# A change to a kernel

A Trainium2 kernel in raw Bass for eight cores. Each change is traced through the code before it is run; then its result is given, and at the end why.

## The inputs

From the reference program:

~~~python
kernel_name = 'mk_seq_postln_d1_jaxref_1024_9dcb24'
def setup_inputs(seed: int = 0):
    np.random.seed(seed)
    _w = jnp.asarray
    def _L0_attn_setup():
        import jax, jax.numpy as jnp
        import numpy as np
        B, S, D = (4, 2048, 1024)
        key = jax.random.key(seed)
        k1, k2 = jax.random.split(key)
        x = jax.random.normal(k1, (B, S, D), dtype=jnp.float32)
        W = jax.random.normal(k2, (2 * D, D), dtype=jnp.float32) * 0.02
        return {'x': x, 'W': W}
    _L0_attn_in = _L0_attn_setup()
    def _L0_ffn_setup():
        import jax, jax.numpy as jnp
        import numpy as np
        DIM = 1024
        def _reference_tuple_inner(x, W_r, W_k, W_v, mu_r, mu_k):
            B, T, C = x.shape
            x_prev = jnp.concatenate([jnp.zeros((B, 1, C), x.dtype), x[:, :-1, :]], axis=1)
            xr = mu_r * x + (1.0 - mu_r) * x_prev
            xk = mu_k * x + (1.0 - mu_k) * x_prev
            r = jax.nn.sigmoid(jnp.einsum('btc,dc->btd', xr, W_r))
            k = jnp.einsum('btc,dc->btd', xk, W_k)
            k_act = jnp.square(jax.nn.relu(k))
            out = r * jnp.einsum('btc,dc->btd', k_act, W_v)
            new_state = x[:, -1, :]
            return (out, new_state)
        key = jax.random.key(seed)
        ks = jax.random.split(key, 6)
        B, T, C = (8, 2048, DIM)
        x = jax.random.normal(ks[0], (B, T, C), dtype=jnp.float32)
        s = 1.0 / np.sqrt(C)
        W_r = jax.random.uniform(ks[1], (C, C), jnp.float32, -s, s)
        W_k = jax.random.uniform(ks[2], (C, C), jnp.float32, -s, s)
        W_v = jax.random.uniform(ks[3], (C, C), jnp.float32, -s, s)
        mu_r = jax.random.uniform(ks[4], (C,), jnp.float32)
        mu_k = jax.random.uniform(ks[5], (C,), jnp.float32)
        return {'x': x, 'W_r': W_r, 'W_k': W_k, 'W_v': W_v, 'mu_r': mu_r, 'mu_k': mu_k}
    _L0_ffn_in = _L0_ffn_setup()
    _d = {
        "L0_attn_x": _L0_attn_in["x"],
        "L0_attn_W": _L0_attn_in["W"],
        "L0_ffn_W_r": _L0_ffn_in["W_r"],
        "L0_ffn_W_k": _L0_ffn_in["W_k"],
        "L0_ffn_W_v": _L0_ffn_in["W_v"],
        "L0_ffn_mu_r": _L0_ffn_in["mu_r"],
        "L0_ffn_mu_k": _L0_ffn_in["mu_k"],
    }
    _x0 = _d["L0_attn_x"]
    _d["L0_attn_x"] = jax.random.normal(jax.random.fold_in(jax.random.key(seed), 1), (8, 2048, 1024), dtype=_x0.dtype)
    del _x0
    return _d
~~~

## The kernel

This version passes the check below. Parts that the changes do not touch are left out, as marked.

~~~python
import contextlib
import itertools
import numpy as np
import concourse.bass as bass
import concourse.mybir as mybir
# ... lines 6 to 11 stand in the diff
S, D = 2048, 1024
NCH = D // 128
NQ = S // 128
EPS = 1e-5
BASE = 16_416
KB = 1024
NST = 5
NROW = 6
STG_B = 513 * 4 + 12
ORDER = [15, 3, 14, 2, 13, 1, 0, 12, 11, 10, 9, 8, 7, 6, 5, 4]
LAST = ORDER[-1]
POS = {q: p for p, q in enumerate(ORDER)}
def build_program():
    nc = bass.Bass("TRN2", target_bir_lowering=False)
    def din(name, shape):
        return nc.dram_tensor(name, shape, F32, kind="ExternalInput").ap()
# ... lines 28 to 35 left out
    x1t_d = nc.dram_tensor("x1t", [D, S + 128], F32, kind="Internal").ap()
    wc_d = nc.dram_tensor("wc", [3, 2, 7, 512, 512], BF16, kind="Internal").ap()
    ka_d = nc.dram_tensor("ka", [D, S], F32, kind="Internal").ap()
    r_d = nc.dram_tensor("r", [S, D], F32, kind="Internal").ap()
    def at(name, shape, dt, off):
        return nc.alloc_sbuf_tensor_at(name, shape, dt, offset=BASE + off, align_bytes=4).ap()
    def hilo(name, n, w, off):
        hi = at(name + "H", [128, n * w], BF16, off).rearrange("p (c w) -> p c w", w=w)
        lo = at(name + "L", [128, n * w], BF16, off + 2 * n * w).rearrange("p (c w) -> p c w", w=w)
        return hi, lo
    oA, oB, oC, oD, oE, oF, oG = 0, 32 * KB, 64 * KB, 96 * KB, 128 * KB, 160 * KB, 176 * KB
    oST = 192 * KB
    oX = oST + NST * STG_B
    oM = oX + 4 * KB
    K = [hilo("K0", 8, 512, oA), hilo("K1", 8, 512, oB), hilo("K2", 8, 512, oC), hilo("K3", 8, 512, oE)]
    V = [hilo("V0", 4, 1024, oA + 16 * KB), hilo("V1", 4, 1024, oB + 16 * KB),
         hilo("V2", 4, 1024, oC + 16 * KB), hilo("V3", 4, 1024, oF)]
    WK, WV = hilo("WK", 8, 1024, oD), hilo("WV", 8, 1024, oE)
    XP = [hilo("XP0", 8, 512, oF), hilo("XP1", 8, 512, oG), hilo("XP2", 8, 512, oF), hilo("XP3", 8, 512, oG)]
    XQ = [hilo("XQ0", 8, 512, oE + 16 * KB), hilo("XQ1", 8, 512, oE),
          hilo("XQ2", 8, 512, oE + 16 * KB), XP[3]]
    STG = [at(f"STG{i}", [128, 513], F32, oST + i * STG_B) for i in range(NST)]
    PROB = at("PROB", [128, 2048], F32, oD)
    PROBS = at("PROBS", [128, 512], F32, oD + 28 * KB)
# ... lines 60 to 70 stand in the diff
    def slots(name, offs):
        return [at(f"{name}{m}", [128, 4096], BF16, o).rearrange("p (h c w) -> p h c w", h=2, w=512)
                for m, o in enumerate(offs)]
    WA = slots("WA", [oE + 16 * KB, oE + 24 * KB, oG + 8 * KB, oF + 8 * KB, oF, oC, oG])
    WB = slots("WB", [oA, oA + 8 * KB, oD + 16 * KB, oA + 24 * KB, oA + 16 * KB, oB + 24 * KB, oD + 8 * KB])
    W = [WA, WB, WA]
    AC = [[(seven(f"AC{b}{p}H", 256, o), seven(f"AC{b}{p}L", 256, o + 3584)) for p, o in enumerate(offs)]
          for b, offs in enumerate([[oD + 24 * KB, oC + 8 * KB, oC + 15 * KB, oC + 22 * KB],
                                    [oE, oE + 7 * KB, oB + 8 * KB, oB + 15 * KB]])]
    TP = [at(f"TP{i}", [128, 1024], F32, o) for i, o in enumerate([oD + 4 * KB, oB, oB + 4 * KB])]
    SU = [at(f"SU{i}", [128, 1024], F32, o) for i, o in enumerate([oX, oD])]
    SN = [at(f"SN{i}", [128, 512], F32, o) for i, o in enumerate([oE + 14 * KB, oC + 29 * KB, oD + 4 * KB])]
    OUT = [at(f"OUT{i}", [128, 512], F32, o) for i, o in enumerate([oD + 6 * KB, oB + 22 * KB, oST + 4 * STG_B])]
    RR = [at(f"RR{i}", [128, 1024], F32, oA + o * KB) for i, o in enumerate([0, 4, 24, 28, 8, 12])]
    X1 = [at(f"X1_{i}", [128, 1024], F32, o)
          for i, o in enumerate([oA + 16 * KB, oA + 20 * KB, oB + 24 * KB, oB + 28 * KB, oD + 8 * KB, oD + 12 * KB])]
    IDN = at("IDN", [128, 128], F32, oM)
    MASK = at("MASK", [128, 128], F32, oM + 512)
    MUR = at("MUR", [128, NCH], F32, oM + 1024)
    MUK = at("MUK", [128, NCH], F32, oM + 1056)
    NEGM = [at(f"NEGM{i}", [128, 1], F32, oM + 1088 + 4 * i) for i in range(3)]
    MX4 = at("MX4", [128, 4], F32, oM + 1104)
    Z4 = [at(f"Z4_{i}", [128, 4], F32, oM + (1120, 1336, 1352)[i]) for i in range(3)]
    ZC = at("ZC", [128, 1], F32, oM + 1136)
    RZ = [at(f"RZ{i}", [128, 1], F32, oM + 1140 + 4 * i) for i in range(2)]
    BN = at("BN", [128, 12], F32, oM + 1152)
    MV = [at(f"MV{i}", [128, 2], F32, oM + 1200 + 8 * i) for i in range(2)]
    VE = [at(f"VE{i}", [128, 1], F32, oM + 1216 + 4 * i) for i in range(2)]
    RS = [at(f"RS{i}", [128, 1], F32, oM + 1224 + 4 * i) for i in range(2)]
    NEGH = at("NEGH", [128, 1], F32, oM + 1232)
    CONST0 = nc.alloc_sbuf_tensor_at("CONST0", [128, 1], F32, offset=BASE + oM + 1236, align_bytes=4)
    nc.const_aps.register(F32, 0.0, CONST0.ap())
    NM = [at(f"NM{i}", [128, 1], F32, oM + 1240 + 4 * i) for i in range(2)]
    NB = [at(f"NB{i}", [128, 1], F32, oM + 1248 + 4 * i) for i in range(2)]
    SM = [at(f"SM{i}", [128, 1], F32, oM + 1256 + 4 * i) for i in range(2)]
    SQ = [at(f"SQ{i}", [128, 1], F32, oM + 1264 + 4 * i) for i in range(2)]
    MUR1 = at("MUR1", [128, NCH], F32, oM + 1272)
    MUK1 = at("MUK1", [128, NCH], F32, oM + 1304)
    ZERO = at("ZERO", [128, 512], F32, oX)
    PS = [nc.alloc_psum_tensor(f"ps{i}", [128, 512], F32).ap() for i in range(8)]
    stack = contextlib.ExitStack()
    def sem(name):
        return stack.enter_context(nc.semaphore(name))
    ld_c = sem("ld_c")
    ld_st = [sem(f"ld_st{i}") for i in range(NST)]
    ld_z, st_x1, st_xt = ([sem(f"{n}{i}") for i in range(2)] for n in ("ld_z", "st_x1", "st_xt"))
    st_zero = sem("st_zero")
    st_w = {o: sem(f"st_w{o // KB}") for o in sorted(set(UNIT_AT))}
    ld_w = [sem(f"ld_w{i}") for i in range(3)]
# ... lines 120 to 125 stand in the diff
    pe_m = {m: sem(f"pe_m{m}") for m in range(1, 8)}
    v_step, v_st, v_p, v_pt = sem("v_step"), sem("v_st"), sem("v_p"), sem("v_pt")
    v_negm, v_z, v_var, v_x1 = sem("v_negm"), sem("v_z"), sem("v_var"), sem("v_x1")
    v_ut, v_w, v_mx, v_ac = sem("v_ut"), sem("v_w"), sem("v_mx"), sem("v_ac")
    v_c = {k: sem(f"v_c{k}") for k in (11, 22, 21, 12)}
    v_u = {k: sem(f"v_u{k}") for k in (2, 3, 4)}
    v_last = sem("v_last")
    v_rm, v_y, v_init = sem("v_rm"), sem("v_y"), sem("v_init")
    a_st, a_p, a_pt, a_exp, a_xt = sem("a_st"), sem("a_p"), sem("a_pt"), sem("a_exp"), sem("a_xt")
    a_w, a_mx, a_ac, a_u1, a_y = sem("a_w"), sem("a_mx"), sem("a_ac"), sem("a_u1"), sem("a_y")
# ... lines 136 to 142 stand in the diff
        c = slice(h * 512, (h + 1) * 512)
        return "st", d[cc * 128:(cc + 1) * 128, c], w[0][:, cc, c], w[1][:, cc, c]
    CH = []
    N = {}
    def add(name, items):
        N[name] = (len(CH), len(CH) + len(items))
        CH.extend(items)
    def unit(u):
        d, p = (fk_d, fr_d, fv_d)[u // 4], u % 4
        add(f"u{u}", [("w", d[c * 128:(c + 1) * 128, h * 512:(h + 1) * 512], u) for c in (p, p + 4) for h in range(2)])
    def mixed(x):
        tt, p = 3 - x % 16 // 4, x % 4
        add(f"m{x}", [("m", x1t_d[c * 128:(c + 1) * 128, tt * 512 + 127:tt * 512 + 640], 2 * x + e)
                      for e, c in enumerate((p + 4, p))])
# ... lines 157 to 180 stand in the diff
        last[i] = n
    def landed(wait, n):
        wait(ld_st[PLACE[n]], 16 * NTH[n])
    n_plain = list(itertools.accumulate(1 if c[0] == "st" else 0 for c in CH))
    def plain(n):
# ... lines 186 to 192 stand in the diff
        return ("V" if (j >= 2) != (tt == 3) else "K"), j % 2, tt
    def G(q):
        return q // 4 + 1
    def first(q):
        return sum(G(p) for p in ORDER[:POS[q]])
    def wid(q, g):
        return min(512, (q + 1) * 128 - g * 512)
    def before(q):
        return ORDER[POS[q] - 1] if POS[q] > 0 else None
    def after(q):
        return ORDER[POS[q] + 1] if POS[q] < 15 else None
    FIRST = [(15, 0), (15, 1), (15, 2), (15, 3), (3, 0)]
    SCORES = {15: [(14, 0), (14, 1)], 3: [(14, 2), (14, 3), (2, 0)], 14: [(13, 0), (13, 1)],
              2: [(13, 2), (13, 3), (1, 0), (0, 0)], 13: [(12, 0), (12, 1)], 1: [(12, 2), (12, 3)],
              0: [(11, 0)], 12: [(11, 1), (11, 2)], LAST: []}
    for q in range(11, LAST, -1):
        SCORES[q] = [(q - 1, g) for g in range(G(q - 1))]
    def ended(blocks):
        return [c for c, g in blocks if g == G(c) - 1]
    def place(q, g):
        w = wid(q, g)
        return PS[g][:, 0:w] if q > 3 else PS[5][:, 0:w] if q == 0 else PS[4][:, 0:w]
# ... lines 215 to 217 left out
    def there(q, g):
        if q == 0:
            return 2
        p = before(q)
        while p is not None and (G(p) <= g or (p > 3) != (q > 3)):
            p = before(p)
        return p
    def stored(wait, units):
        for u in units:
            wait(st_w[UNIT_AT[u]], 32 * UNIT_AT[:u + 1].count(UNIT_AT[u]))
    PTI, NPT, OLDPT, PHI, OLDPH, lastt, lasth = [], [], [], [], [], {}, {}
    for k in range(40):
        i = k % 3 if k < first(11) else k % 2
        j = k % 2 if k < first(7) else 2
        PTI.append(i)
        OLDPT.append(lastt.get(i))
        NPT.append(1 if OLDPT[k] is None else NPT[OLDPT[k]] + 1)
        PHI.append(j)
        OLDPH.append(lasth.get(j))
        lastt[i], lasth[j] = k, k
    def turned(wait, k):
        wait(ld_pt[PTI[k]], 16 * NPT[k])
    def at_once(q):
# ... lines 241 to 248 stand in the diff
        return (3 - n % 8 // 2) * 512
    PROD = {1: (2, 0), 2: (0, 1), 3: (6, 2), 4: (1, 6), 5: (3, 3), 6: (4, 4), 7: (5, 5)}
    ORDER_P = (1, 2, 6, 7, 5, 4, 3)
    QUARTERS = [(i, j, u) for u in range(2) for i, j in ((0, 0), (1, 1), (1, 0), (0, 1))]
    BANKS = (0, 1, 2, 3, 6, 7)
    BANKS8 = (4, 5, 2, 3, 6, 7, 0, 1)
    def bank(n, k):
        t = 7 * n + ORDER_P.index(k)
        return PS[BANKS[t % 6] if t < 14 else BANKS8[(t - 14) % 8]]
# ... lines 258 to 260 left out
    def product_read(wait, n, k):
        if k == 1:
            wait(a_u1, n + 1)
        elif k in (6, 7, 5):
# ... lines 265 to 273 left out
    def pair_free(wait, x):
        if x >= 6:
            wait(v_ac, 2 * (x - 1))
        elif x >= 4:
            wait(pe_s, 40)
        elif x > 0:
            wait(v_ac, 2 * x)
        else:
            wait(v_pt, first(8) + 3)
    def sync_program(sy):
        def store_unit(u):
            sy.wait_ge(v_w, u + 1)
            o, p = unit_out(u), u % 4
            for h in range(2):
                dst = wc_d[u // 4, h, :, p * 128:(p + 1) * 128, :].rearrange("m p w -> p m w")
                sy.dma_start(out=dst, in_=o[h]).then_inc(st_w[UNIT_AT[u]], 16)
        def load(n):
            if OLD[n] is not None:
# ... lines 292 to 296 left out
                else:
                    sy.wait_ge(v_w, old[2] + 1)
            dst = STG[PLACE[n]] if CH[n][0] == "m" else STG[PLACE[n]][:, 0:512]
            sy.dma_start(out=dst, in_=CH[n][1]).then_inc(ld_st[PLACE[n]], 16)
            if OLD[n] is not None and CH[OLD[n]][0] == "w" and OLD[n] + 1 == N[f"u{CH[OLD[n]][2]}"][1]:
                store_unit(CH[OLD[n]][2])
        def load_half(s, m, h, done):
            src = wc_d[s, h, m, :, :].rearrange("(c p) w -> p c w", p=128)
            sy.dma_start(out=W[s][m][:, h], in_=src).then_inc(done, 16)
        def load_slot(s, m, done):
            for h in range(2):
                load_half(s, m, h, done)
# ... lines 309 to 319 left out
        def store_out(o):
            b, (i, j, u) = o // 8, QUARTERS[o % 8]
            t0 = tokens(2 * b) + i * 256
            if b < 4:
                sy.wait_ge(a_ka, o + 1)
                r0 = j * 512 + u * 256
                dst = ka_d[r0:r0 + 256, t0:t0 + 256].rearrange("(t p) s -> p t s", p=128)
                sy.dma_start(out=dst, in_=OUT[o % 3].rearrange("p (t s) -> p t s", s=256)).then_inc(st_o[o % 3], 16)
            else:
                sy.wait_ge(a_sig, o - 32 + 1)
                dst = r_d[t0 + u * 128:t0 + u * 128 + 128, j * 512:(j + 1) * 512]
                sy.dma_start(out=dst, in_=OUT[o % 3]).then_inc(st_o[o % 3], 16)
# ... lines 332 to 353 left out
        for n in range(12):
            load(n)
        sy.dma_start(out=IDN, in_=ident_d).then_inc(ld_c, 16)
# ... lines 357 to 363 stand in the diff
            sy.wait_ge(v_pt, k + 1)
            if OLDPT[k] is not None:
# ... lines 366 to 410 stand in the diff
        for x in (5, 6, 7):
            load_unit(x)
        for b in range(12):
            s = b // 4
            for u in range(2):
                y, t = 4 * b + 4 + 2 * u, 2 * (b - 8) + u
                def refill(y):
                    x = y + 4 if y + 4 < 32 else y + 2
                    if 32 <= x < 48 or y + 4 < 32:
                        if x == 8:
                            for i in range(2):
                                sy.wait_ge(st_xt[i], 16 * 16)
# ... lines 423 to 425 left out
                def store(k):
                    store_out(8 * b + k)
                    if k in (0, 2, 3, 5, 6) and b % 4 < 3:
                        i = 5 * (b % 4) + (0, 2, 3, 5, 6).index(k)
                        if i == 0 and b == 0:
                            sy.wait_ge(pe_pv, 40)
                            sy.wait_ge(pe_s, 40)
                        elif i == 0:
                            sy.wait_ge(pe_m[3], 8)
                        elif i == 10 and b == 2:
# ... lines 436 to 471 left out
    def gpsimd_program(gp):
        done = [0]
        def step(ins):
            ins.then_inc(g_step, 1)
            done[0] += 1
# ... lines 477 to 482 stand in the diff
                if m >= 18:
                    gp.wait_ge(a_y, m - 17)
                step(gp.tensor_scalar(VE[m % 2], SQ[m % 2], 1.0 / D, EPS, op0=ALU.mult, op1=ALU.add))
            else:
                gp.wait_ge(v_var, m + 1 if m < 16 else 17)
            gp.tensor_tensor(RS[m % 2], VE[m % 2], NEGH, op=ALU.pow).then_inc(g_rs, 1)
            if 16 <= m < 31:
                gp.wait_ge(g_rs, m + 1)
                gp.tensor_tensor(NB[m % 2], NM[m % 2], RS[m % 2], op=ALU.mult).then_inc(g_nb, 1)
        def sums(x):
            if x < 32:
                gp.wait_ge(v_mx, 2 * x + 2)
            else:
                gp.wait_ge(ld_t[x % 2], 32 * ((x - 32) // 2 + 1))
            if x < 5:
# ... lines 498 to 504 stand in the diff
                gp.wait_ge(v_ac, 2 * (x - 1))
            a12, a22, a11, a21 = (tp(x)[:, k * 256:(k + 1) * 256] for k in range(4))
            s1, s2, s3, s4 = (su(x)[:, k * 256:(k + 1) * 256] for k in range(4))
            step(gp.tensor_tensor(s1, a21, a22, op=ALU.add))
            gp.tensor_tensor(s3, a11, a21, op=ALU.subtract)
            step(gp.tensor_tensor(s2, s1, a11, op=ALU.subtract))
            gp.tensor_tensor(s4, a12, s2, op=ALU.subtract).then_inc(g_s, 1)
        adds = [0]
        def residual(b, k):
# ... lines 514 to 516 left out
            gp.wait_ge(ld_x1[g % NROW], 16 * (g // NROW + 1))
            adds[0] += 1
            gp.wait_ge(v_rm, adds[0])
            gp.tensor_tensor(X1[g % NROW][:, c], X1[g % NROW][:, c], RR[g % NROW][:, c], op=ALU.add).then_inc(g_add, 1)
        gp.wait_ge(pe_p, 8)
        gp.memset(ZERO, 0.0).then_inc(g_zero, 1)
        gp.wait_ge(g_zero, 1)
        for i in range(2):
            dst = x1t_d[i * 512:(i + 1) * 512, 0:128].rearrange("(c p) s -> p c s", p=128)
            gp.dma_start(out=dst, in_=ZERO.rearrange("p (c s) -> p c s", s=128)).then_inc(st_zero, 16)
        gp.wait_ge(v_init, 1)
        gp.wait_ge(pe_p, 64)
        load_z(ORDER[0])
        load_z(ORDER[1])
        for m, q in enumerate(ORDER):
            x = MIXES[after(q)] if after(q) in MIXES else None
            rstd(m)
            if q == LAST:
                sums(4)
# ... lines 536 to 547 stand in the diff
        for x in range(6, 37):
            sums(x)
        for t in range(8):
# ... lines 551 to 565 left out
    def tensor_program(te):
        def triple(out, a, b, at_first, at_last):
            te.matmul(out, a[0], b[0], start=at_first, stop=False)
            te.matmul(out, a[0], b[1], start=False, stop=False)
            return te.matmul(out, a[1], b[0], start=False, stop=at_last)
        def staged(n):
            te.wait_ge(v_st, plain(n))
        for cc in range(NCH):
            staged(3 * cc + 1)
            for j in range(8):
# ... lines 576 to 578 left out
                mm = triple(PS[j], (WK[0][:, cc, c], WK[1][:, cc, c]),
                            (XP[0][0][:, cc, :], XP[0][1][:, cc, :]), cc == 0, cc == NCH - 1)
                if cc == NCH - 1:
                    mm.then_inc(pe_p, 1)
        for ss in range(2, 16):
            kind, h, tt = proj(ss)
            for cc in range(NCH):
                if ss < 4:
                    staged(N["wv"][0] + 8 * (ss - 2) + cc)
                elif ss % 4 == 0:
                    staged(N[f"x{tt}"][0] + cc)
                for j in range(4):
                    if cc == 0:
                        te.wait_ge(v_p, 4 * (ss - 2) + j + 1)
# ... lines 593 to 600 left out
                    mm = triple(PS[(ss % 2) * 4 + j], a, b, cc == 0, cc == NCH - 1)
                    if cc == NCH - 1:
                        mm.then_inc(pe_p, 1)
        def scores(blocks):
            for q, g in blocks:
                if (q, g) in ((11, 0), (7, 0), (3, 0)):
                    staged(N[{11: "xq2", 7: "xq1b", 3: "xq0"}[q]][1] - 1)
                x = XQ[q // 4]
                c = slice((q % 4) * 128, (q % 4 + 1) * 128)
                w, p = wid(q, g), there(q, g)
                if p is not None:
                    te.wait_ge(a_exp, first(p) + g + 1)
                elif q == 15 and g < 3:
# ... lines 614 to 621 stand in the diff
                mm.then_inc(pe_s, 1)
# ... lines 623 to 641 stand in the diff
            m, w = PROD[k]
            turn = 7 * n + ORDER_P.index(k)
            ps = bank(n, k)
            if 0 in parts:
                if k == 1 and n in (0, 8, 16):
                    te.wait_ge(ld_w[s], 32 * (5 if s == 0 else 7))
                elif k == 6 and u == 0:
                    te.wait_ge(v_ac, 8 * b + 8)
                elif k == 4 and n == 0:
                    te.wait_ge(ld_wg, 32 * 2)
                if turn < 4:
                    te.wait_ge(a_exp, 40)
                elif turn < 6:
                    te.wait_ge(v_z, 16)
                elif turn in (14, 15):
                    te.wait_ge(a_xt, 32)
                else:
                    old = turn - (6 if turn < 14 else 8)
                    product_read(te.wait_ge, old // 7, ORDER_P[old % 7])
            ac = AC[b % 2]
            for t in range(2 if s == 0 else 1):
                for p in parts:
                    if k in (1, 2) and u == 0 and t == 0:
                        te.wait_ge(v_ac, 8 * b + 2 * p + 1)
                    if s == 0:
                        c = slice((2 * u + t) * 128, (2 * u + t + 1) * 128)
                        mm = triple(ps[:, t * 256:(t + 1) * 256], (W[s][w][:, 0, p, c], W[s][w][:, 1, p, c]),
                                    (ac[p][0][:, m, :], ac[p][1][:, m, :]), t + p == 0, t + p == 4)
                    else:
                        c = slice(u * 128, (u + 1) * 128)
                        mm = triple(ps, (ac[p][0][:, m, c], ac[p][1][:, m, c]),
                                    (W[s][w][:, 0, p, :], W[s][w][:, 1, p, :]), p == 0, p == 3)
            if 3 in parts:
                mm.then_inc(pe_m[k], 1)
        te.wait_ge(ld_c, 64)
        scores(FIRST)
        for q in ORDER:
            n = G(q)
            prev = before(q)
# ... lines 681 to 703 stand in the diff
                turned(te.wait_ge, first(q) + g)
                pt = PT[PTI[first(q) + g]]
                w = wid(q, g)
                nj = w // 128
                for j in range(nj):
# ... lines 709 to 711 left out
                    te.matmul(PS[6], ph, vh[:, j, 0:512], start=beg, stop=False)
                    te.matmul(PS[7], ph, vh[:, j, 512:1024], start=beg, stop=False)
                    te.matmul(PS[6], ph, vl[:, j, 0:512], start=False, stop=False)
                    te.matmul(PS[7], ph, vl[:, j, 512:1024], start=False, stop=False)
                    te.matmul(PS[6], pl, vh[:, j, 0:512], start=False, stop=end)
# ... lines 717 to 723 stand in the diff
                for k in ORDER_P:
                    product(2 * b + u, k, (3,) if b == u == 0 and k in (1, 2) else (0, 1, 2, 3))
                    if b == 0 and u == 0 and k == 5:
                        flip_x(LAST, 0)
                        flip_x(LAST, 1)
    def vector_program(ve):
# ... lines 730 to 741 left out
        def low_p(ss):
            kind, h, tt = proj(ss)
            for j in range(4):
                ve.wait_ge(a_p, 4 * ss + j + 1)
                ps = PS[(ss % 2) * 4 + j]
                if kind == "K":
                    minus(K[tt][1][:, 4 * h + j, :], K[tt][0][:, 4 * h + j, :], ps).then_inc(v_p, 1)
                else:
                    c = slice(h * 512, (h + 1) * 512)
                    minus(V[tt][1][:, j, c], V[tt][0][:, j, c], ps).then_inc(v_p, 1)
# ... lines 752 to 756 left out
        def weight_1(u):
# ... lines 758 to 761 left out
            if u > 0:
                ve.wait_ge(v_w, u)
# ... lines 764 to 773 left out
        def weight_2(u):
# ... lines 775 to 779 left out
            minus(flat(ol, 5, 7), flat(oh, 5, 7), UT).then_inc(v_w, 1)
        def weight_unit(u):
            weight_1(u)
            weight_2(u)
# ... lines 784 to 786 left out
        low_p(0)
        low_p(1)
        low_st(34, 40)
        low_p(2)
        low_st(40, 48)
        weight_unit(0)
# ... lines 793 to 818 stand in the diff
        def row_max(q, g):
            w = wid(q, g)
            ve.wait_ge(pe_s, first(q) + g + 1)
            if g == G(q) - 1:
# ... lines 823 to 825 left out
        def neg_max(q):
            ve.reduce_max(NEGM[POS[q] % 3], MX4[:, 0:G(q)], axis=AX.X, negate=True).then_inc(v_negm, 1)
        def low_p_t(q, g):
            k, w = first(q) + g, wid(q, g)
# ... lines 830 to 832 left out
        def inv_sum(q):
            ve.wait_ge(a_exp, first(q) + G(q))
            step(ve.reduce_sum(ZC, Z4[POS[q] % 3][:, 0:G(q)], axis=AX.X))
            step(ve.tensor_scalar_mul(ZC, ZC, 2.0))
            step(ve.reciprocal(RZ[POS[q] % 2], ZC))
# ... lines 838 to 843 left out
        def normal(m, buf):
            ve.wait_ge(g_rs, m + 1)
            return ve.tensor_scalar(buf, buf, MV[m % 2][:, 0:1], RS[m % 2],
                                    op0=ALU.subtract, op1=ALU.mult)
        def attn_rows(q):
            m = POS[q]
            ve.wait_ge(ld_z[m % 2], 16 * (m // 2 + 1))
            ve.wait_ge(pe_pv, first(q) + G(q))
# ... lines 852 to 856 left out
        def attn_stats(q):
            ve.wait_ge(v_z, POS[q] + 1)
# ... lines 859 to 876 left out
        def low_probs(q, a, b):
            for g in range(a, min(b, G(q))):
# ... lines 879 to 884 left out
        for q in ORDER:
            prev, nxt = before(q), after(q)
            early = nxt is not None and nxt not in ended(SCORES[q])
            if prev is not None:
                attn_rows(prev)
                attn_stats(prev)
# ... lines 891 to 900 stand in the diff
                        low_st(*half("xq2", 0, 4))
                if c in ended([(c, g)]):
                    neg_max(c)
            if q == 13:
                low_st(*half("xq2", 4, 8))
            if q == LAST:
                normal(POS[prev], Z[POS[prev] % 2]).then_inc(v_x1, 1)
            if prev in MIXES:
                low_unit(MIXES[prev])
            if nxt is not None and not early:
# ... lines 911 to 918 stand in the diff
                low_probs(nxt, at_once(nxt), 2)
        gated = [0]
        def add_up(out, a, ps, count):
# ... lines 922 to 937 left out
        def quarter(b, k):
# ... lines 939 to 943 left out
            elif 3 <= o < 67:
                ve.wait_ge(st_o[o % 3], 16 * (o // 3))
            elif o >= 67:
# ... lines 947 to 970 left out
        for b in range(12):
            for u in range(2):
                n, k, y = 2 * b + u, 4 * u, 4 * b + 4 + 2 * u
                if n == 0:
# ... lines 975 to 978 left out
                    normal(15, Z[1]).then_inc(v_x1, 1)
# ... lines 980 to 1019 left out
    def scalar_program(sc):
        def high_st(a, b):
            for n in range(a, b):
                landed(sc.wait_ge, n)
                sc.copy(CH[n][2], STG[PLACE[n]][:, 0:512]).then_inc(a_st, 1)
        def high_p(ss):
            kind, h, tt = proj(ss)
            for j in range(4):
                sc.wait_ge(pe_p, 4 * ss + j + 1)
                ps = PS[(ss % 2) * 4 + j]
                if kind == "K":
                    sc.copy(K[tt][0][:, 4 * h + j, :], ps).then_inc(a_p, 1)
                else:
                    sc.copy(V[tt][0][:, j, h * 512:(h + 1) * 512], ps).then_inc(a_p, 1)
        def flat(t, a, b):
            return t[:, a:b, :].rearrange("p m w -> p (m w)")
# ... lines 1036 to 1043 stand in the diff
                sc.copy(oh[:, m, :], STG[PLACE[n + k]][:, 0:512]).then_inc(a_w, 1)
            for h in range(2):
                sc.wait_ge(v_ut, 2 * u + h + 1)
                sc.copy(flat(oh, 3 + 2 * h, 5 + 2 * h), UT).then_inc(a_w, 1)
        sc.wait_ge(v_init, 1)
        sc.copy(SM[0], NEGH)
        high_st(0, 34)
        high_p(0)
        high_p(1)
        high_st(34, 40)
        high_p(2)
        high_st(40, 48)
        weight_unit(0)
# ... lines 1057 to 1088 stand in the diff
            w = wid(q, g)
            if g == 0:
                sc.wait_ge(v_negm, POS[q] + 1)
            p = there(q, g)
            if p is not None:
                sc.wait_ge(v_pt, first(p) + g + 1)
            sc.activation(out=prob(q, g), in_=place(q, g), func=AF.Exp, bias=NEGM[POS[q] % 3], scale=1.0,
                          accum_out=Z4[POS[q] % 3][:, g:g + 1]).then_inc(a_exp, 1)
        def high_p_t(q, g):
            k, w = first(q) + g, wid(q, g)
            sc.wait_ge(a_exp, k + 1)
            if OLDPH[k] is not None:
                turned(sc.wait_ge, OLDPH[k])
            if k == first(7):
# ... lines 1103 to 1112 stand in the diff
            for e, n in enumerate(range(*N[f"m{x}"])):
                cc = x % 4 + 4 * (1 - e)
                landed(sc.wait_ge, n)
                sc.activation(out=tp(x)[:, e * 512:(e + 1) * 512], in_=STG[PLACE[n]][:, 1:513],
                              func=AF.Identity, scale=mu[:, cc:cc + 1]).then_inc(a_mx, 1)
        def high_pieces(x):
            b, p = x // 4, x % 4
            if x == 0:
                turned(sc.wait_ge, first(7) - 1)
                turned(sc.wait_ge, first(7) - 2)
            elif x == 1:
                sc.wait_ge(pe_pv, first(8) + 3)
            elif x == 4:
                sc.wait_ge(pe_s, 40)
            elif x == 7:
                sc.wait_ge(pe_pv, 40)
            elif b >= 2 and p == 0:
# ... lines 1130 to 1134 left out
            sc.copy(flat(AC[b % 2][p][0], 0, 3), tp(x)[:, 0:768]).then_inc(a_ac, 1)
        def high_sums(x):
            sc.wait_ge(g_s, x + 1)
            sc.copy(flat(AC[x // 4 % 2][x % 4][0], 3, 7), su(x)).then_inc(a_ac, 1)
# ... lines 1139 to 1142 left out
        def high_probs(q, a, b):
            for g in range(a, min(b, G(q))):
                high_p_t(q, g)
        def softmax(blocks, nxt):
            chunks = ended(blocks)
            if nxt is not None and nxt not in chunks:
                high_probs(nxt, 0, 2)
            for c in chunks:
                for g in range(G(c)):
                    expo(c, g)
                    if c == nxt and g == min(1, G(c) - 1):
                        high_probs(c, 0, at_once(c))
        softmax(FIRST, 15)
        for q in ORDER:
            prev = before(q)
# ... lines 1158 to 1185 stand in the diff
                high_pieces(MIXES[q])
        scale(4)
        scale(5)
        def copy_u1(n):
# ... lines 1190 to 1192 left out
            sc.copy(SN[0], bank(n, 1)).then_inc(a_u1, 1)
        def finish(b, k):
# ... lines 1195 to 1202 left out
            elif b < 8:
# ... lines 1204 to 1283 left out
~~~

## The check

Each version is built for the chip and then run in the instruction-level simulator with its race detector on. The run must end, and the outputs must be finite and agree with the reference within bounds. A version can fail by a data race, a semaphore race, a deadlock, NaN or inf, wrong values, a read of memory that it has not written, or a refusal by the build. The simulator fills memory that was never written with NaN and refuses most reads of bytes that still belong to an earlier tile.

## Change 1, to the kernel above

~~~diff
--- before.py
+++ after.py
@@ -6,6 +6,7 @@
 from concourse.bass_utils import run_bass_kernel_spmd
 F32 = mybir.dt.float32
 BF16 = mybir.dt.bfloat16
+U16 = mybir.dt.uint16
 AF = mybir.ActivationFunctionType
 ALU = mybir.AluOpType
 AX = mybir.AxisListType
@@ -60,11 +61,14 @@
     PH = [at(f"PH{i}", [128, 1024], BF16, o) for i, o in enumerate([oD + 24 * KB, oD + 26 * KB, oST + 4 * STG_B])]
     PT = [at(f"PT{i}", [128, 1024], BF16, o) for i, o in enumerate([oD + 8 * KB, oD + 10 * KB, oD + 30 * KB])]
     Z = [at(f"Z{i}", [128, 1024], F32, oD + 12 * KB + i * 4 * KB) for i in range(2)]
+    ZP = [at(f"ZP{i}", [128, 1024], U16, oX + i * 2 * KB) for i in range(2)]
+    ZT = at("ZT", [128, 1024], U16, oST + 4 * STG_B)
     XTS = [at(f"XTS{i}", [128, 512], F32, oD + 20 * KB + i * 2 * KB) for i in range(2)]
     UT = at("UT", [128, 1024], F32, oX)
     def seven(name, w, off):
         return at(name, [128, 7 * w], BF16, off).rearrange("p (m w) -> p m w", w=w)
-    UNIT_AT = [oC, oC + 16 * KB, oC, oC + 16 * KB, oC, oC + 16 * KB, oG, oC + 16 * KB, oG, oF, oE + 16 * KB, oG]
+    UNIT_AT = [oC, oC + 16 * KB, oC, oC + 16 * KB, oC, oC + 16 * KB,
+               oG, oC + 16 * KB, oC + 16 * KB, oG, oF, oE + 16 * KB]
     UO = {o: (seven(f"UO{o}H", 512, o), seven(f"UO{o}L", 512, o + 7 * KB)) for o in sorted(set(UNIT_AT))}
     def unit_out(u):
         return UO[UNIT_AT[u]]
@@ -120,6 +124,7 @@
     ld_wg = sem("ld_wg")
     ld_t = [sem(f"ld_t{i}") for i in range(2)]
     ld_pt = [sem(f"ld_pt{i}") for i in range(3)]
+    ld_zt = sem("ld_zt")
     st_o = [sem(f"st_o{i}") for i in range(3)]
     ld_r, ld_x1, st_y = ([sem(f"{n}{i}") for i in range(NROW)] for n in ("ld_r", "ld_x1", "st_y"))
     pe_p, pe_s, pe_t, pe_pv = sem("pe_p"), sem("pe_s"), sem("pe_t"), sem("pe_pv")
@@ -136,7 +141,7 @@
     a_re, a_ka, a_sig = sem("a_re"), sem("a_ka"), sem("a_sig")
     a_sm, a_nm, a_sq = sem("a_sm"), sem("a_nm"), sem("a_sq")
     g_rs, g_nb, g_s, g_add = sem("g_rs"), sem("g_nb"), sem("g_s"), sem("g_add")
-    g_step, g_zero = sem("g_step"), sem("g_zero")
+    g_step, g_zero, g_zp = sem("g_step"), sem("g_zero"), sem("g_zp")
     def xs(tt, cc, x):
         return "st", x0_d[cc * 128:(cc + 1) * 128, tt * 512:(tt + 1) * 512], x[0][:, cc, :], x[1][:, cc, :]
     def ws(d, h, cc, w):
@@ -157,24 +162,23 @@
     add("first", [y for cc in range(NCH) for y in (xs(0, cc, XP[0]), ws(wk_d, 0, cc, WK), ws(wk_d, 1, cc, WK))])
     add("wv", [ws(wv_d, h, cc, WV) for h in range(2) for cc in range(NCH)])
     add("x1", [xs(1, cc, XP[1]) for cc in range(NCH)])
-    unit(0)
-    unit(1)
+    for u in range(5):
+        unit(u)
     add("x2", [xs(2, cc, XP[2]) for cc in range(NCH)])
-    for u in range(2, 9):
+    for u in range(5, 10):
         unit(u)
     add("x3", [xs(3, cc, XP[3]) for cc in range(NCH)])
-    unit(9)
     unit(10)
+    unit(11)
     add("xq0", [xs(0, cc, XQ[0]) for cc in range(NCH)])
     add("xq2", [xs(2, cc, XQ[2]) for cc in range(NCH)])
-    unit(11)
     add("xq1a", [xs(1, cc, XQ[1]) for cc in range(4)])
     add("xq1b", [xs(1, cc, XQ[1]) for cc in range(4, 8)])
     for x in range(32):
         mixed(x)
     PLACE, NTH, OLD, last = [], [], [], {}
     for n in range(len(CH)):
-        i = n % NST if n < N["m0"][0] else (n - N["m0"][0]) % 4
+        i = n % NST if n < N["xq2"][0] else (n - N["xq2"][0]) % 4
         PLACE.append(i)
         OLD.append(last.get(i))
         NTH.append(1 if OLD[n] is None else NTH[OLD[n]] + 1)
@@ -186,7 +190,7 @@
         return n_plain[n]
     def half(name, a, b):
         return N[name][0] + a, N[name][0] + b
-    CASTS = {11: N["xq1a"], 10: N["xq1b"]}
+    CASTS = {12: N["xq1a"], 11: N["xq1b"]}
     MIXES = {ORDER[11 + x]: x for x in range(4)}
     def proj(ss):
         tt, j = ss // 4, ss % 4
@@ -241,8 +245,7 @@
         return 2 if q > 7 or q < 4 else 1
     def t_x(q, i):
         return 2 * POS[q] + i
-    def t_bank(q, i):
-        return PS[5] if q == 15 else PS[4 + i]
+    BY_DMA = 8
     def stage(n):
         return n // 8
     def tokens(n):
@@ -357,7 +360,7 @@
         sy.dma_start(out=MASK, in_=mask_d).then_inc(ld_c, 16)
         sy.dma_start(out=MUR, in_=mur_d).then_inc(ld_c, 16)
         sy.dma_start(out=MUK, in_=muk_d).then_inc(ld_c, 16)
-        for n in range(12, N["xq2"][0] + 5):
+        for n in range(12, N["xq2"][0] + 4):
             load(n)
         def turn(q, g):
             k, w = first(q) + g, wid(q, g)
@@ -366,45 +369,66 @@
                 sy.wait_ge(pe_pv, OLDPT[k] + 1)
             sy.dma_start_transpose(out=PT[PTI[k]][:, 0:2 * w].rearrange("p (c s) -> p c s", s=128),
                                    in_=PH[PHI[k]][:, 0:2 * w]).then_inc(ld_pt[PTI[k]], 16)
+        def turn_rows(q, i):
+            sy.wait_ge(g_zp, t_x(q, i) + 1)
+            if t_x(q, i) > 0:
+                sy.wait_ge(a_xt, t_x(q, i))
+            sy.dma_start_transpose(out=ZT.rearrange("p (c s) -> p c s", s=128), in_=ZP[i]).then_inc(ld_zt, 16)
         def loads(a, b):
             for n in range(a, b):
                 load(n)
         for q in ORDER:
             for g in range(G(q)):
                 if (q, g) == (13, 3):
-                    loads(*half("xq2", 5, 8))
+                    loads(*half("xq2", 4, 8))
+                if (q, g) in ((14, 3), (13, 3)):
+                    turn_rows(before(q), 0)
+                elif (q, g) == (12, 1):
+                    turn_rows(13, 1)
+                elif (q, g) == (12, 3):
+                    turn_rows(1, 0)
                 elif (q, g) == (11, 2):
-                    loads(N["xq1a"][0] + 1, N["xq1b"][0] + 1)
+                    turn_rows(0, 1)
                     sy.wait_ge(pe_pv, first(12) + 4)
                     load_half(0, 4, 0, ld_w[0])
                 elif (q, g) == (10, 2):
-                    loads(*half("xq1b", 1, 4))
+                    load_half(0, 3, 0, ld_w[0])
                 turn(q, g)
-            if q == 0:
-                loads(N["u11"][0], N["xq1a"][0] + 1)
+            if q in (3, 2):
+                turn_rows(before(q), 0)
+            if q in (3, 14, 2, 13):
+                turn_rows(before(q), 1)
+            elif q == 0:
+                turn_rows(13, 0)
+                loads(*N["xq1a"])
+            elif q == 12:
+                turn_rows(1, 1)
+                turn_rows(0, 0)
             elif q == 11:
+                turn_rows(12, 0)
+                loads(*N["xq1b"])
                 load_half(0, 4, 1, ld_w[0])
+                turn_rows(12, 1)
             elif q == 10:
-                load_slot(0, 3, ld_w[0])
+                load_half(0, 3, 1, ld_w[0])
+                stored(sy.wait_ge, range(12))
+                load_slot(0, 6, ld_wg)
             elif q == 9:
-                sy.wait_ge(pe_s, first(8) + 3)
-                load_slot(0, 0, ld_w[0])
+                load_slot(0, 2, ld_wg)
                 for i in range(2):
                     sy.wait_ge(st_xt[i], 16 * (POS[11] + 1))
                 sy.wait_ge(st_zero, 32)
                 load_unit(0)
                 load_unit(1)
             elif q == 8:
-                load_slot(0, 1, ld_w[0])
+                load_slot(0, 0, ld_w[0])
             elif q == 7:
                 load_unit(2)
-                load_slot(0, 5, ld_w[0])
+                load_slot(0, 1, ld_w[0])
             elif q == 6:
                 load_unit(3)
-                stored(sy.wait_ge, range(12))
-                load_slot(0, 6, ld_wg)
+                load_slot(0, 5, ld_w[0])
             elif q == 5:
-                load_slot(0, 2, ld_wg)
                 for i in range(2):
                     sy.wait_ge(st_xt[i], 16 * (POS[7] + 1))
                 load_unit(4)
@@ -477,6 +501,12 @@
             gp.wait_ge(g_step, done[0])
         def load_z(q):
             gp.dma_start(out=Z[POS[q] % 2], in_=xtok_d[q * 128:(q + 1) * 128, :]).then_inc(ld_z[POS[q] % 2], 16)
+        def store_x1t(m):
+            q = ORDER[m]
+            for i in range(2):
+                gp.wait_ge(a_xt, 2 * m + i + 1)
+                dst = x1t_d[i * 512:(i + 1) * 512, (q + 1) * 128:(q + 2) * 128].rearrange("(c p) s -> p c s", p=128)
+                gp.dma_start(out=dst, in_=XTS[i].rearrange("p (c s) -> p c s", s=128)).then_inc(st_xt[i], 16)
         def rstd(m):
             if 16 <= m < 31:
                 gp.wait_ge(a_sq, m - 15)
@@ -498,7 +528,7 @@
                 if x > 0:
                     gp.wait_ge(v_ac, 2 * x)
                 else:
-                    gp.wait_ge(v_w, 12)
+                    gp.wait_ge(ld_zt, 16 * 2 * BY_DMA)
             elif x == 5:
                 gp.wait_ge(v_pt, 40)
             else:
@@ -536,12 +566,23 @@
                 sums(5)
             gp.wait_ge(v_x1, m + 1)
             gp.dma_start(out=x1_d[q * 128:(q + 1) * 128, :], in_=Z[m % 2]).then_inc(st_x1[m % 2], 16)
-            for i in range(2):
-                gp.wait_ge(a_xt, 2 * m + i + 1)
-                dst = x1t_d[i * 512:(i + 1) * 512, (q + 1) * 128:(q + 2) * 128].rearrange("(c p) s -> p c s", p=128)
-                gp.dma_start(out=dst, in_=XTS[i].rearrange("p (c s) -> p c s", s=128)).then_inc(st_xt[i], 16)
+            if m < BY_DMA:
+                if m > 0:
+                    gp.wait_ge(ld_zt, 32 * m)
+                for i in range(2):
+                    words = Z[m % 2][:, i * 512:(i + 1) * 512].bitcast(U16).rearrange("p (s w) -> p w s", w=2)
+                    gp.tensor_copy(ZP[i][:, 0:512], words[:, 1, :])
+                    gp.tensor_copy(ZP[i][:, 512:1024], words[:, 0, :]).then_inc(g_zp, 1)
+                if m > 0:
+                    store_x1t(m - 1)
+            else:
+                if m == BY_DMA:
+                    store_x1t(m - 1)
+                store_x1t(m)
             if m < 14:
                 gp.wait_ge(st_x1[m % 2], 16 * (m // 2 + 1))
+                if m < BY_DMA:
+                    gp.wait_ge(g_zp, 2 * m + 2)
                 load_z(ORDER[m + 2])
             if x is not None:
                 sums(x)
@@ -614,8 +655,6 @@
                     te.wait_ge(v_p, 60)
                 else:
                     te.wait_ge(v_p, 64)
-                if q < 2:
-                    te.wait_ge(a_xt, t_x(3, 1 - q) + 1)
                 for dc in range(NCH):
                     mm = triple(place(q, g), (x[0][:, dc, c], x[1][:, dc, c]),
                                 (K[g][0][:, dc, 0:w], K[g][1][:, dc, 0:w]), dc == 0, dc == NCH - 1)
@@ -623,19 +662,13 @@
         def flip_x(q, i):
             e = t_x(q, i)
             te.wait_ge(v_x1, POS[q] + 1)
-            if e == 0:
-                te.wait_ge(v_p, 64)
-            elif e == 1:
-                te.wait_ge(a_xt, 1)
-            elif q == 3 and i == 0:
-                te.wait_ge(a_exp, first(2) + 1)
-            elif q == 14:
+            if POS[q] == BY_DMA:
                 te.wait_ge(a_exp, first(1 - i) + 1)
             else:
                 te.wait_ge(a_xt, e - 1)
             for j in range(4):
                 c = i * 512 + j * 128
-                mm = te.transpose(t_bank(q, i)[:, j * 128:(j + 1) * 128], Z[POS[q] % 2][:, c:c + 128], IDN)
+                mm = te.transpose(PS[4 + i][:, j * 128:(j + 1) * 128], Z[POS[q] % 2][:, c:c + 128], IDN)
             mm.then_inc(pe_t, 1)
         def product(n, k, parts=(0, 1, 2, 3)):
             s, u, b = stage(n), n % 2, n // 2
@@ -681,23 +714,10 @@
             if q == LAST:
                 product(0, 1, (0, 1, 2))
                 product(0, 2, (0, 1, 2))
-            elif q == 3:
-                scores(SCORES[q][0:2])
-                flip_x(15, 0)
-                scores(SCORES[q][2:])
-            elif q == 13:
-                for i in range(2):
-                    scores(SCORES[q][i:i + 1])
-                    flip_x(14, i)
-            elif q in (0, 12):
-                scores(SCORES[q][0:1])
-                flip_x(13 if q == 0 else 1, 0)
-                flip_x(13 if q == 0 else 1, 1)
-                scores(SCORES[q][1:])
             else:
                 scores(SCORES[q])
             for g in range(n):
-                if g == n - 1 and q < 15 and n > 1:
+                if g == n - 1 and POS[q] > BY_DMA:
                     flip_x(prev, 0)
                 if g == 0 and q < 15:
                     te.wait_ge(v_z, POS[q])
@@ -717,7 +737,7 @@
                     mm = te.matmul(PS[7], pl, vh[:, j, 512:1024], start=False, stop=end)
                     if j == nj - 1:
                         mm.then_inc(pe_pv, 1)
-                    if g == n - 1 and j == 0 and (n > 1 or q == 3) and q < 15:
+                    if g == n - 1 and j == 0 and POS[q] > BY_DMA:
                         flip_x(prev, 1)
         for b in range(12):
             for u in range(2):
@@ -793,26 +813,27 @@
         low_p(3)
         weight_unit(1)
         low_p(4)
+        weight_unit(2)
+        low_p(5)
+        weight_unit(3)
+        weight_unit(4)
+        low_p(6)
         low_st(*N["x2"])
-        low_p(5)
-        weight_unit(2)
-        weight_unit(3)
-        low_p(6)
-        weight_unit(4)
+        weight_unit(5)
         low_p(7)
-        weight_unit(5)
         weight_unit(6)
+        weight_unit(7)
         low_p(8)
-        weight_unit(7)
+        weight_unit(8)
         low_p(9)
-        weight_unit(8)
+        weight_unit(9)
         low_p(10)
         low_st(*N["x3"])
         low_p(11)
-        weight_unit(9)
+        weight_unit(10)
         low_p(12)
         low_p(13)
-        weight_unit(10)
+        weight_unit(11)
         low_p(14)
         low_st(*N["xq0"])
         low_p(15)
@@ -891,10 +912,10 @@
             inv_sum(q)
             for i, (c, g) in enumerate(SCORES[q]):
                 row_max(c, g)
-                if i == 0 and prev is not None:
-                    normal(POS[prev], Z[POS[prev] % 2]).then_inc(v_x1, 1)
                 if i == 0:
                     low_probs(q, 2, 4)
+                    if prev is not None:
+                        normal(POS[prev], Z[POS[prev] % 2]).then_inc(v_x1, 1)
                     if early:
                         low_probs(nxt, 0, 2)
                     if q == 13:
@@ -911,8 +932,6 @@
                 low_probs(nxt, 0, at_once(nxt))
             if q in CASTS:
                 low_st(*CASTS[q])
-            if q == 12:
-                weight_unit(11)
             if q in MIXES:
                 mix(MIXES[q])
             if nxt is not None:
@@ -1036,8 +1055,6 @@
         def weight_unit(u):
             n = N[f"u{u}"][0]
             oh = unit_out(u)[0]
-            if u == 11:
-                sc.wait_ge(pe_s, first(12) + 4)
             stored(sc.wait_ge, [v for v in range(u) if UNIT_AT[v] == UNIT_AT[u]][-1:])
             for m, k in enumerate((0, 2, 3)):
                 landed(sc.wait_ge, n + k)
@@ -1057,32 +1074,33 @@
         high_p(3)
         weight_unit(1)
         high_p(4)
+        weight_unit(2)
+        high_p(5)
+        weight_unit(3)
+        weight_unit(4)
+        high_p(6)
         high_st(*N["x2"])
-        high_p(5)
-        weight_unit(2)
-        weight_unit(3)
-        high_p(6)
-        weight_unit(4)
+        weight_unit(5)
         high_p(7)
-        weight_unit(5)
         weight_unit(6)
+        weight_unit(7)
         stored(sc.wait_ge, [4])
         high_p(8)
-        weight_unit(7)
+        weight_unit(8)
         high_p(9)
-        weight_unit(8)
-        stored(sc.wait_ge, [7])
+        weight_unit(9)
+        stored(sc.wait_ge, [8])
         high_p(10)
-        stored(sc.wait_ge, [8])
+        stored(sc.wait_ge, [9])
         high_st(*N["x3"])
         high_p(11)
-        weight_unit(9)
-        stored(sc.wait_ge, [9])
+        weight_unit(10)
+        stored(sc.wait_ge, [10])
         high_p(12)
         high_p(13)
-        weight_unit(10)
+        weight_unit(11)
         high_p(14)
-        stored(sc.wait_ge, [10])
+        stored(sc.wait_ge, [11])
         high_st(*N["xq0"])
         high_p(15)
         def expo(q, g):
@@ -1103,10 +1121,16 @@
                 sc.wait_ge(v_st, plain(N["xq1b"][1] - 1))
             sc.copy(PH[PHI[k]][:, 0:w], prob(q, g)).then_inc(a_pt, 1)
         def rows_t(q, i):
-            sc.wait_ge(pe_t, t_x(q, i) + 1)
-            if q < 15:
+            if POS[q] > 0:
                 sc.wait_ge(st_xt[i], 16 * POS[q])
-            sc.copy(XTS[i], t_bank(q, i)).then_inc(a_xt, 1)
+            if POS[q] < BY_DMA:
+                sc.wait_ge(ld_zt, 16 * (t_x(q, i) + 1))
+                words = XTS[i].bitcast(U16).rearrange("p (s w) -> p w s", w=2)
+                sc.copy(words[:, 1, :], ZT[:, 0:512])
+                sc.copy(words[:, 0, :], ZT[:, 512:1024]).then_inc(a_xt, 1)
+            else:
+                sc.wait_ge(pe_t, t_x(q, i) - 2 * BY_DMA + 1)
+                sc.copy(XTS[i], PS[4 + i]).then_inc(a_xt, 1)
         def scale(x):
             mu = MUK if x < 16 else MUR
             pair_free(sc.wait_ge, x)
@@ -1158,28 +1182,30 @@
             high_probs(q, 2, 4)
             if prev in MIXES:
                 high_sums(MIXES[prev])
-            if q == 3:
-                rows_t(15, 0)
-            elif q in (13, 0, 12):
-                for i in range(2):
-                    rows_t({13: 14, 0: 13, 12: 1}[q], i)
+            if q == 12:
+                rows_t(13, 1)
+                rows_t(1, 0)
+            elif q == 11:
+                rows_t(0, 1)
             softmax(SCORES[q], after(q))
             if q == 13:
                 sc.wait_ge(pe_s, first(0) + 1)
                 high_st(*N["xq2"])
             if q in MIXES:
                 scale(MIXES[q])
-            if G(q) > 1 and q < 15:
+            if q == 0:
+                rows_t(13, 0)
+            elif q == 12:
+                rows_t(1, 1)
+            elif q not in (15, 1):
                 rows_t(prev, 0)
                 rows_t(prev, 1)
-            elif q == 3:
-                rows_t(15, 1)
-            if q == 11:
+            if q == 12:
                 sc.wait_ge(pe_s, first(12) + 4)
             if q in CASTS:
                 high_st(*CASTS[q])
             if q == 12:
-                weight_unit(11)
+                rows_t(0, 0)
             if q != LAST:
                 high_probs(after(q), at_once(after(q)), 2)
             if q in MIXES:
~~~

### Trace

1. Hunks in order.
- U16 is added. ZP0/ZP1 are 2 KB each at oX. ZT is 2 KB at oST+4*STG_B, the bytes of STG4, PH2 and OUT2.
- UNIT_AT is changed. Semaphores ld_zt and g_zp are new.
- The chunk order of CH changes, places become mod 4 from xq2, and CASTS becomes {12, 11}.
- t_bank goes and BY_DMA = 8 arrives.
- The sync program gets turn_rows, new load points, and moved weight slots.
- GpSimd gets the ZP copies, a delayed store_x1t, and a new first wait in sums.
- TensorE loses the flips for positions 0 to 7 and the a_xt wait in scores.
- VectorE and ScalarE get a new weight order, a later `normal`, and new rows_t points.

2. Layout of the split. `words[:, 1, :]` (high halves) goes to ZP 0:512 and the low halves to 512:1024. Block c of 128 columns transposes to ZT[p, c*128+s], so ZT[:, 0:512] holds the high halves in the order of XTS. ScalarE writes them back to word 1 and word 0. Values up to 65535 are exact in fp32, so the bits survive both copies.

3. Is the transpose legal? The elements are 2 bytes and 128 partitions is a multiple of 16. The Trainium skill's DMA page asks for 2-byte data, issue from SP or ACT, an SBUF destination and 32-byte alignment. ZT starts at 16416+196608+8256, a multiple of 32. ZP starts at 16416+196608+10320, which is 16 modulo 32. The skill does not say whether the source must meet the alignment, nor whether the builder takes uint16 beside bf16. This remains a risk; no printed line refuses it.

4. Order of turn_rows on sync, with e = 2*POS+i. After q=3: 0, 1. At (14,3): 2; after 14: 3. After 2: 4, 5. At (13,3): 6; after 13: 7. After 0: 8. At (12,1): 9; at (12,3): 10; after 12: 11, 12. At (11,2): 13. After 11: 14, 15. ScalarE's rows_t runs in the same sequence: 15 at q=3, 3 at 14, 14 at 2, 2 at 13, then 8 at q=0, 9 and 10 before softmax of 12, 11 and 12 after it, 13 before softmax of 11, then 14 and 15. The counts `a_xt >= e` and `ld_zt >= 16*(e+1)` match, and only one such transpose is in flight.

5. ZP reuse. GpSimd at m waits `ld_zt, 32 * m`, so both reads of m-1 are over. At m=0 the old users are ZERO and UT; `v_x1 >= 1` follows every weight unit on VectorE. UT's first write after the ZERO DMA lies in left-out lines. sums(0) writes SU0 only after ld_zt 256, which is all sixteen.

6. ZT reuse. STG4 takes no chunk from xq2 on. Its last chunks are read before `normal(0)`, hence before g_zp 1. PH2 is first written at k=32 (q=7), after ScalarE's own rows_t(12,1) at q=11. The 16 chunks xq2..xq1b are a multiple of 4, so m0 starts at place 0.

7. Does a cycle form at the middle trip? e=9 sits before turn(12,1). It needs g_zp 10, from gp m=4, which needs v_x1 5 (VectorE at q=1) and ld_zt 128 (e=7, after q=13). It also needs a_xt 9, from rows_t(13,0) at q=0. ScalarE's high_p_t(12,3), k=19, needs turn(12,1), which is thereby reachable.
Next, e=10 before turn(12,3) needs g_zp 11 (v_x1 6 from VectorE at q=0, and ld_zt 160 from e=9) and a_xt 10. rows_t(1,0) needs st_xt[0] 80, from store_x1t(4) at gp m=5, which waits a_xt 10. No ring.
k=21 then needs turn(12,3), which waits v_pt 20. VectorE does low_probs(12,2,4) before the moved `normal`, and that needs only k=19.

8. Last DMA trips. e=13 at (11,2) needs g_zp 14: m=6, normal(0) in the iteration of 12, ld_zt 192 (e=11). e=14 needs g_zp 15: normal(12) follows low_probs(11,2,4), whose k=22 needs turn(11,0), issued earlier. VectorE at q=11 needs Z of position 7, loaded at gp m=5. At q=10 it needs position 8, loaded at m=6 after a_xt 12, from rows_t(1,1) at q=12. These move forward.

9. Early trips. e=2 before turn(14,3) needs normal(3), which follows low_probs(14,2,4); k=8 needs turn(14,1). k=11 needs turn(2,0), behind e=3, whose a_xt 3 comes at q=14. xq2 4..7 wait for low_st 0..3 at q=13, whose high copies ScalarE has made before it needs chunk 4. No stall.

10. PSUM. The remaining flips start with q=11 at the trip q=10. `first(1 - i) + 1` covers PS4 (last read by exp of 1) and PS5 (exp of 0). Later ones wait a_xt e-1, the occupant e-2. `pe_t >= e-16+1` counts only those. With early flips gone, (1,0) in PS4 is guarded by there(1)=2. Turns 14 and 15 wait a_xt 32, still reached.

11. Weight stores. Unit 7 and unit 8 share oC+16K. store_unit(7) comes with load u9[0], which waits v_w 8, not unit 8. K2 waits three stores at oC, V2 waits five at oC+16K; unit 10 at oF follows pe_p 48 and is stored before V3. Unit 11 at oE+16K follows pe_p 56, after the last WV use, and is stored before xq0.

12. Moved slots. Slot 0 at oE+16K loses its `pe_s, first(8) + 3` wait. It now follows turn(8,2), which waits v_pt 32, behind the exp of (8,2) and so behind its scores. Slots 6 and 2 at oG follow pe_pv 20, past the last XQ3 scores. Slots 4 and 3 at oF wait pe_pv 20, past V3. ld_w[0] still gets five slots and ld_wg two.

13. Is Z overwritten under a reader? `gp.wait_ge(g_zp, 2 * m + 2)` precedes load_z for m < 8, and store_x1t(m) supplies a_xt for m >= 8. XTS waits st_xt 16*POS.

14. No failing access was found. The riskiest new accesses are the write and reuse of ZP and ZT, closed by `ld_zt, 32 * m` and `a_xt, t_x(q, i)`. The remaining doubt is the build's view of the 16-byte-aligned uint16 source, and the left-out lines. The forecast is a pass.

Verdict before the run: it passes the check (chance of passing: 77 in 100).

### Result

The version passed the check. It also gave the right result on a Trainium2 chip.

## Why change 1 passed

A near version deadlocked:

~~~text
DeadlockException: Deadlock detected!
simulate(): machine quiescent with 5 timeline(s) still parked — deadlock:
  Core 0: SP waits for ACT, ACT waits for SP.
  Core 0: SP is stuck at I-584 (EventSemaphore, just before kernel.py:376): a_xt (Sem187) is 10 and must be >= 11. ACT I-11353 (TensorCopy, kernel.py:1130) would add 1, but comes 7 instructions after I-11346, where ACT is stuck; 21 more instructions would add to it.
  Core 0: ACT is stuck at I-11346 (EventSemaphore, just before kernel.py:1122): ld_pt1 (Sem125) is 96 and must be >= 112. SP I-588 (DmaTransposeAnt, kernel.py:370) would add 16, but comes 4 instructions after I-584, where SP is stuck; 10 more instructions would add to it.
[cut]
~~~

From that version to this one:

~~~diff
--- before.py
+++ after.py
@@ -388,5 +388,4 @@
                 elif (q, g) == (12, 3):
                     turn_rows(1, 0)
-                    turn_rows(1, 1)
                 elif (q, g) == (11, 2):
                     turn_rows(0, 1)
@@ -404,4 +403,5 @@
                 loads(*N["xq1a"])
             elif q == 12:
+                turn_rows(1, 1)
                 turn_rows(0, 0)
             elif q == 11:
@@ -1185,4 +1185,5 @@
             if q == 12:
                 rows_t(13, 1)
+                rows_t(1, 0)
             elif q == 11:
                 rows_t(0, 1)
@@ -1196,5 +1197,4 @@
                 rows_t(13, 0)
             elif q == 12:
-                rows_t(1, 0)
                 rows_t(1, 1)
             elif q not in (15, 1):
~~~

The risky place is the crossing of two waits between SP and ACT around chunk 12. `turn_rows` waits `a_xt, t_x(q, i)`, so `turn_rows(1, 1)` needs `a_xt` 11, which `rows_t(1, 0)` supplies. `high_p_t(11, 1)` is k = 21 and waits through `turned(sc.wait_ge, OLDPH[k])` for k = 19, the transpose of `turn(12, 3)`.

In the near version SP issued `turn_rows(1, 1)` before `turn(12, 3)`. ACT ran `rows_t(1, 0)` only after `softmax(SCORES[q], after(q))`, which contains k = 21. The message shows both ends: SP has `a_xt` 10 and needs 11; ACT has `ld_pt1` 96 and needs 112. k = 19 is the seventh use of PT1 (1, 4, 7, 10, 13, 16, 19), and 7 x 16 = 112.

Here `turn_rows(1, 1)` stands after the loop that issues `turn(12, 3)`, and `rows_t(1, 0)` stands before the softmax. Its own wait on `ld_zt`, 176, is met by `turn_rows(1, 0)`, which needs `a_xt` 10, not 11. Either move alone appears to open this ring; not run. The rule, from the code, is that of two in-order queues that wait on each other, at least one must issue what the other awaits before its own blocking wait; in the near version neither did.

The trace in hindsight. The forecast was right. Steps 4 and 7 decided it: e = 10 before `turn(12, 3)`, e = 11 after it, and k = 21 needing that turn. Step 7 is false in "st_xt[0] 80, from store_x1t(4) at gp m=5, which waits a_xt 10": the i = 0 store waits `2 * m + i + 1` = 9; 10 belongs to the i = 1 store. The conclusion stands. Step 5 rested on left-out lines for UT against the ZERO DMA, and the simulator's race detector reported nothing. The doubt in steps 3 and 14 about a uint16 source 16 bytes off a 32-byte boundary is settled for this shape: the build took it and the chip gave the right result.

To carry over. When an added DMA on an in-order queue waits for another engine's progress, list both queues around it and check that the awaited instruction precedes every wait on that engine for a later DMA of the same queue, here `rows_t(1, 0)` against k = 21 and `turn(12, 3)`.
